# A change to a kernel

A Trainium2 kernel in raw Bass. Each change is traced through the code before it is run; then its result is given, and at the end why.

## The inputs

From the reference program:

~~~python
kernel_name = 'mk_xattn_seq_d2_seqx_r2_2a613f'
~~~

The reference program's inputs, by name, type and shape:

~~~text
x: float32 [2, 2048, 512]
ctx_1024: float32 [2, 77, 512]
mask_BxSxS2_ik0: int32 [2, 2048, 77]
L0_xattn_Wq: float32 [512, 512]
L0_xattn_bq: float32 [512]
L0_xattn_Wk: float32 [512, 512]
L0_xattn_bk: float32 [512]
L0_xattn_Wv: float32 [512, 512]
L0_xattn_bv: float32 [512]
L1_xattn_W_qkv: float32 [1536, 512]
L1_xattn_b_qkv: float32 [1536]
L1_xattn_W_o: float32 [512, 512]
L1_xattn_b_o: float32 [512]
L1_xattn_ln_gamma: float32 [512]
L1_xattn_ln_beta: float32 [512]
~~~

## The kernel

This version passes the check below. Parts that the changes do not touch are left out, as marked.

~~~python
from contextlib import ExitStack
import concourse.bass as bass
from concourse import mybir
F32 = mybir.dt.float32
F32R = mybir.dt.float32r
I32 = mybir.dt.int32
ALU = mybir.AluOpType
ACT = mybir.ActivationFunctionType
AX_X = mybir.AxisListType.X
BATCH, SEQ, DIM, KEYS = 2, 2048, 512, 77
HEADS = 16
HEAD_DIM = DIM // HEADS
P = 128
CH = DIM // P
GROUP_HEADS = P // HEAD_DIM
TILES = 4
BLOCK = TILES * P
BLOCKS = BATCH * SEQ // BLOCK
UNITS = BLOCKS * CH
GCOLS = GROUP_HEADS * KEYS
KC = 3
KROWS = -(-GCOLS // KC)
KSTART = [min(c * KROWS, GCOLS - KROWS) for c in range(KC)]
NEG = -1000000000.0
LN_EPS = 1e-05
SCALE = 1.0 / float(HEAD_DIM) ** 0.5
TURN = 2 * CH
FIRST = TURN
TURNS = 2
LOOP_END = FIRST + TURN * TURNS
SP_TURNS = 2
OUT_SHARE = [5, 5, 5, 8, 7, 8, 7, 4, 4, 4, 3, 0]
STEPS = UNITS + 6
def xattn_kernel(nc, xT, x, mask, ctxT, w0k, w0q, w0v, w1q, w1k, w1v, w1o, cols, rows, out):
    with ExitStack() as ctx:
        def sb(name, shape, dt=F32, stack=ctx):
            return stack.enter_context(nc.sbuf_tensor(name, shape, dt))
        def sem(name):
            return ctx.enter_context(nc.semaphore(name))
        with ExitStack() as prep:
            raw1 = sb("raw1", [P, CH, DIM], F32, prep)
            v1_h = sb("v1_h", [KEYS, BATCH, DIM], F32R, prep)
            v1_l = sb("v1_l", [KEYS, BATCH, DIM], F32R, prep)
            ctxT_sb = sb("ctxT_sb", [P, CH, BATCH * KEYS], F32, prep)
            v1T = sb("v1T", [P, CH, BATCH * KEYS], F32, prep)
            raw3 = sb("raw3", [P, CH, DIM], F32, prep)
            v0o = sb("v0o", [KEYS, BATCH, DIM], F32, prep)
            raw0 = sb("raw0", [P, CH, DIM], F32, prep)
            raw2 = sb("raw2", [P, CH, DIM], F32, prep)
            v0T = sb("v0T", [P, CH, BATCH * KEYS], F32, prep)
            k0T = sb("k0T", [P, CH, BATCH * KEYS], F32, prep)
# ... lines 52 to 62 left out
        wo_h = sb("wo_h", [P, CH, DIM], F32R)
        wo_l = sb("wo_l", [P, CH, DIM], F32R)
# ... lines 65 to 68 left out
        v0_h = sb("v0_h", [KEYS, BATCH, DIM], F32R)
        v0_l = sb("v0_l", [KEYS, BATCH, DIM], F32R)
# ... lines 71 to 93 left out
        rc = sb("rc", [P, 2, TILES, GROUP_HEADS])
        bn6 = sb("bn6", [P, TILES, 6])
        both = sb("both", [P, TILES, 3])
        diff = sb("diff", [P, TILES])
        within = sb("within", [P, TILES])
        between = sb("between", [P, TILES])
        ve = sb("ve", [P, TILES])
        rs = sb("rs", [P, TILES])
        nb = sb("nb", [P, TILES])
        bank = [ctx.enter_context(nc.psum_tensor(f"bank{n}", [P, 512], F32)) for n in range(8)]
        ps_q, ps_s, ps_t, ps_pv, ps_out, ps_0 = bank[0], bank[1:3], bank[3:5], bank[5], bank[6], bank[7]
        ld_ctx, ld_cols, ld_rows = sem("ld_ctx"), sem("ld_cols"), sem("ld_rows")
        ld_w0k, ld_w0q, ld_w0v, ld_w1q = sem("ld_w0k"), sem("ld_w0q"), sem("ld_w0v"), sem("ld_w1q")
        ld_w1k, ld_w1v, ld_w1o = sem("ld_w1k"), sem("ld_w1v"), sem("ld_w1o")
        ld_xT, ld_mask, ld_bo = sem("ld_xT"), sem("ld_mask"), sem("ld_bo")
        ld_x = [sem(f"ld_x{t}") for t in range(TILES)]
        vd_placed = sem("vd_placed")
        stored = [sem(f"stored{t}") for t in range(TILES)]
        mm_k0T, mm_a0, mm_c0, mm_v0T = sem("mm_k0T"), sem("mm_a0"), sem("mm_c0"), sem("mm_v0T")
        mm_v0, mm_u, mm_k1T, mm_v1T, mm_v1 = sem("mm_v0"), sem("mm_u"), sem("mm_k1T"), sem("mm_v1T"), sem("mm_v1")
        k0T_ready, v0T_ready, k1T_ready, v1T_ready = sem("k0T_ready"), sem("v0T_ready"), sem("k1T_ready"), sem("v1T_ready")
        wq_h_ready, wo_h_ready, u_h_ready, v1_h_ready = sem("wq_h_ready"), sem("wo_h_ready"), sem("u_h_ready"), sem("v1_h_ready")
        bk1_ready = sem("bk1_ready")
        a0_ready, c0_ready, bq0_ready, u_ready, v0o_ready = sem("a0_ready"), sem("c0_ready"), sem("bq0_ready"), sem("u_ready"), sem("v0o_ready")
        v0_h_ready, v0_ready, kd_h_ready, kd_ready = sem("v0_h_ready"), sem("v0_ready"), sem("kd_h_ready"), sem("kd_ready")
        v1_ready, wq_ready, wo_ready = sem("v1_ready"), sem("wq_ready"), sem("wo_ready")
        ident_zero, ident_ready, kd_zero, vd_zero, const_ready = sem("ident_zero"), sem("ident_ready"), sem("kd_zero"), sem("vd_zero"), sem("const_ready")
        q_done, s_done, t_done, pv_done, out_done = sem("q_done"), sem("s_done"), sem("t_done"), sem("pv_done"), sem("out_done")
# ... lines 122 to 132 left out
        def units(i, k):
            return TURN * i + k
        def tiles(i, k, t):
            return TILES * TURN * i + TILES * k + t
        def chunks(i, k, c):
            return KC * TURN * i + KC * k + c
        def blocks(i, b):
            return 2 * i + b
        def wait(eng, semaphore, count):
            if not (type(count) is int and count <= 0):
                eng.wait_ge(semaphore, count)
        def unit_exists(i, k):
            return type(i) is not int or 0 <= k < UNITS
        def block_exists(i, b):
            return type(i) is not int or 0 <= b < BLOCKS
        def run(eng, step):
            for k in range(FIRST):
                step(0, k)
            with eng.Fori(0, TURNS) as i:
                for k in range(FIRST, FIRST + TURN):
                    step(i, k)
            for k in range(LOOP_END, STEPS):
                step(0, k)
        def part3(a_h, a_l, b_h, b_l):
            return ((a_h, b_h), (a_l, b_h), (a_h, b_l))
        def f32(ap):
            return ap.bitcast(F32)
        def wide(ap, n):
            return ap.unsqueeze(2).to_broadcast([ap.shape[0], ap.shape[1], n])
        block = ctx.enter_context(nc.Block())
        @block.sync
        def _(sp):
            sp.dma_start(ctxT_sb[:], ctxT.rearrange("(c p) k -> p c k", p=P)).then_inc(ld_ctx, 16)
            sp.dma_start(raw0[:], w0k.rearrange("(c p) e -> p c e", p=P)).then_inc(ld_w0k, 16)
            sp.dma_start(raw1[:], w0q.rearrange("(c p) e -> p c e", p=P)).then_inc(ld_w0q, 16)
            sp.dma_start(x_raw[:].rearrange("p c t -> p (c t)"), xT[0, 0]).then_inc(ld_xT, 16)
            sp.dma_start(raw3[:], w0v.rearrange("(c p) e -> p c e", p=P)).then_inc(ld_w0v, 16)
            sp.dma_start(raw2[:], w1q.rearrange("(c p) e -> p c e", p=P)).then_inc(ld_w1q, 16)
            sp.wait_ge(mm_k0T, 2)
            sp.dma_start(raw0[:], w1k.rearrange("(c p) e -> p c e", p=P)).then_inc(ld_w1k, 16)
            sp.wait_ge(mm_a0, 2)
            sp.dma_start(raw1[:], w1v.rearrange("(c p) e -> p c e", p=P)).then_inc(ld_w1v, 16)
            sp.wait_ge(mm_v0T, 2)
            sp.dma_start(raw3[:], w1o.rearrange("(c p) e -> p c e", p=P)).then_inc(ld_w1o, 16)
            def next_inputs(i, b):
                if not block_exists(i, b + 1):
                    return
                j = i + (b + 1) // 2
                wait(sp, xl_ready, CH * blocks(i, b + 1))
                wait(sp, sel0_done, blocks(i, b + 1))
                sp.dma_start(x_raw[:].rearrange("p c t -> p (c t)"), xT[(b + 1) % 2, j]).then_inc(ld_xT, 16)
                sp.dma_start(mask_sb[:].rearrange("p t k -> p (t k)"), mask[(b + 1) % 2, j]).then_inc(ld_mask, 16)
            def load_rows(i, b, t):
                if not block_exists(i, b):
                    return
                wait(sp, stored[t], 16 * blocks(i, b))
                sp.dma_start(y[:, t, :], x[b % 2, TILES * (i + b // 2) + t]).then_inc(ld_x[t], 16)
            def store(i, b):
                if not block_exists(i, b):
                    return
                for t in range(TILES):
                    wait(sp, beta_done, TILES * blocks(i, b) + t + 1)
                    sp.dma_start(out[b % 2, i + b // 2, t], y[:, t, :]).then_inc(stored[t], 16)
                    if t > 0:
                        load_rows(i, b + 1, t - 1)
                load_rows(i, b + 1, TILES - 1)
            next_inputs(0, 0)
            sp.wait_ge(vd_zero, 2)
            sp.wait_ge(v1_h_ready, BATCH)
            sp.wait_ge(v1_ready, BATCH)
            for part, blocks_of in ((v1_h, vd_h), (v1_l, vd_l)):
                for c in range(KC):
                    done = KSTART[c] if c == 0 else KSTART[c - 1] + KROWS
                    while done < KSTART[c] + KROWS:
# ... lines 207 to 214 left out
                        done += m
            sp.wait_ge(v0o_ready, BATCH)
            sp.wait_ge(kd_ready, GROUP_HEADS)
            for t in range(TILES):
                load_rows(0, 0, t)
# ... lines 220 to 227 left out
            for t in range(TILES):
                sp.wait_ge(stored[t], 16 * BLOCKS)
        @block.gpsimd
        def _(pool):
            def x_rest(i, b, c):
                if not block_exists(i, b):
                    return
                wait(pool, xh_ready, CH * blocks(i, b) + c + 1)
                nc.gpsimd.tensor_tensor(x_l[:, c], x_raw[:, c], f32(x_h[:, c]), ALU.subtract).then_inc(xl_ready, 1)
            nc.gpsimd.memset(ident[:], 0.0).then_inc(ident_zero, 1)
            pool.wait_ge(ident_zero, 1)
            nc.gpsimd.affine_select(out=ident[:], in_=ident[:], compare_op=ALU.not_equal, fill=1.0, base=0,
                                    pattern=[[-1, P]], channel_multiplier=1).then_inc(ident_ready, 1)
            nc.gpsimd.memset(minus_half[:], -0.5).then_inc(const_ready, 1)
            for part in (kd_h, kd_l):
                nc.gpsimd.memset(f32(part[:]), 0.0).then_inc(kd_zero, 1)
            for c in range(CH):
                x_rest(0, 0, c)
            for part in (vd_h, vd_l):
                nc.gpsimd.memset(f32(part[:]), 0.0).then_inc(vd_zero, 1)
            def scale_probs(i, k, t):
                if not unit_exists(i, k):
                    return
                wait(pool, rcp_done, tiles(i, k, t) + 1)
                ap = prob[:, k % 2, t].rearrange("p (h k) -> p h k", k=KEYS)
                nc.gpsimd.tensor_tensor(ap, ap, wide(rc[:, k % 2, t], KEYS), ALU.mult).then_inc(prob_done, 1)
            def root(i, b, h):
                if not block_exists(i, b):
                    return
                own = slice(2 * h, 2 * h + 2)
                wait(pool, var_done, 2 * blocks(i, b) + h + 1)
                nc.gpsimd.tensor_tensor(rs[:, own], ve[:, own], minus_half[:, own], ALU.pow).then_inc(rs_done, 1)
            def affine(i, b, t):
                if not block_exists(i, b):
                    return
                m = TILES * blocks(i, b) + t
                wait(pool, z_done, m + 1)
                nc.gpsimd.tensor_tensor(y[:, t], y[:, t], rows_sb[:, 0], ALU.mult).then_inc(gamma_done, 1)
                wait(pool, gamma_done, m + 1)
                nc.gpsimd.tensor_tensor(y[:, t], y[:, t], rows_sb[:, 1], ALU.add).then_inc(beta_done, 1)
            def step(i, k):
                g, b = k % CH, k // CH
                scale_probs(i, k - 1, 3)
                if type(i) is int and k == 1:
                    for c in range(CH):
                        pool.wait_ge(wo_h_ready, c + 1)
                        nc.gpsimd.tensor_tensor(wo_l[:, c], raw3[:, c], f32(wo_h[:, c]), ALU.subtract).then_inc(wo_ready, 1)
                if g == 3:
                    x_rest(i, b + 1, 2)
                    x_rest(i, b + 1, 3)
                if g == 0:
                    affine(i, b - 2, 0)
                scale_probs(i, k, 0)
                if g == 0:
                    root(i, b - 2, 1)
                if g == 1:
                    affine(i, b - 2, 2)
                scale_probs(i, k, 1)
                if g == 3:
                    root(i, b - 1, 0)
                if g == 0:
                    affine(i, b - 2, 1)
                scale_probs(i, k, 2)
                if g == 2:
                    x_rest(i, b + 1, 0)
                    x_rest(i, b + 1, 1)
                if g == 1:
                    affine(i, b - 2, 3)
            pool.wait_ge(ld_rows, 16)
            pool.wait_ge(const_ready, 1)
            run(pool, step)
        @block.scalar
        def _(act):
            act.dma_start(cols_sb[:].rearrange("p a c -> p (a c)"), cols).then_inc(ld_cols, 16)
            act.dma_start(mask_sb[:].rearrange("p t k -> p (t k)"), mask[0, 0]).then_inc(ld_mask, 16)
            flat = rows.rearrange("(o n) -> o n", o=1)
            act.dma_start(bo_sb[:], flat[:, 2 * DIM:3 * DIM].to_broadcast([P, DIM])).then_inc(ld_bo, 16)
            act.dma_start(rows_sb[:].rearrange("p a d -> p (a d)"),
                          flat[:, 0:2 * DIM].to_broadcast([P, 2 * DIM])).then_inc(ld_rows, 16)
            def leave(banks, made, to, bias, ready, scale=1.0):
                for c in range(CH):
                    act.wait_ge(made, c // 2 + 1)
                    src = banks[c // 2][:, 0:2 * BATCH * KEYS].rearrange("p (e k) -> p e k", e=2)[:, c % 2]
                    nc.scalar.activation(to[:, c], src, ACT.Identity, bias=bias[:, c:c + 1], scale=scale).then_inc(ready, 1)
            def round_x(i, b, first, last):
                if not block_exists(i, b):
                    return
                wait(act, ld_xT, 16 * (blocks(i, b) + 1))
                wait(act, q_done, CH * blocks(i, b))
                for c in range(first, last):
                    nc.scalar.activation(x_h[:, c], x_raw[:, c], ACT.Copy).then_inc(xh_ready, 1)
            def exp0(i, b):
                if not block_exists(i, b):
                    return
                wait(act, sub0_done, blocks(i, b) + 1)
                wait(act, p0t_done, blocks(i, b))
                nc.scalar.activation(e0[:], m0[:], ACT.Exp).then_inc(exp0_done, 1)
            def round_p0(i, b):
                if not block_exists(i, b):
                    return
                wait(act, p0t_done, blocks(i, b) + 1)
                nc.scalar.activation(p0_h[:, b % 2], ps_0[0:KEYS, :], ACT.Copy).then_inc(p0h_ready, 1)
            def round_q(i, k):
                if not unit_exists(i, k):
                    return
                wait(act, q_done, units(i, k) + 1)
                nc.scalar.activation(q_h[:, k % 2], ps_q[:], ACT.Identity,
                                     bias=cols_sb[:, 3, k % CH:k % CH + 1]).then_inc(qh_ready, 1)
            act.wait_ge(ld_cols, 16)
            leave(bank[1:3], mm_k0T, k0T, cols_sb[:, 1], k0T_ready)
            round_x(0, 0, 0, CH)
            leave(bank[5:7], mm_v0T, v0T, cols_sb[:, 2], v0T_ready)
            exp0(0, 0)
            act.wait_ge(ld_w1q, 16)
            for c in range(CH):
                nc.scalar.activation(wq_h[:, c], raw2[:, c], ACT.Copy).then_inc(wq_h_ready, 1)
            act.wait_ge(bk1_ready, 1)
            leave(bank[1:3], mm_k1T, k1T, bk1_scaled, k1T_ready, scale=SCALE)
            for b in range(BATCH):
                act.wait_ge(mm_u, b + 1)
                nc.scalar.activation(u_h[:, b], bank[5 + b][0:KEYS, :], ACT.Copy).then_inc(u_h_ready, 1)
            round_p0(0, 0)
            round_q(0, 0)
            def exps(i, k, t):
                if not unit_exists(i, k):
                    return
                wait(act, max_done, tiles(i, k, t) + 1)
                for h in range(GROUP_HEADS):
                    own = slice(h * KEYS, (h + 1) * KEYS)
                    e = nc.scalar.activation(prob[:, k % 2, t, own], ps_s[t % 2][:, own], ACT.Exp, bias=mx[:, k % 2, t, h:h + 1])
                e.then_inc(exp_done, 1)
            def round_pt(i, k, c):
                if not unit_exists(i, k):
                    return
                if type(i) is int and k == 0 and c == 0:
                    act.wait_ge(vd_placed, 16 * 12)
                wait(act, t_done, chunks(i, k, c) + 1)
                nc.scalar.activation(pt_h[:, c], ps_t[c % 2][0:KROWS, :], ACT.Copy).then_inc(pth_ready, 1)
            def round_ct(i, k):
                if not unit_exists(i, k):
                    return
                wait(act, pv_done, units(i, k) + 1)
                nc.scalar.activation(ct_h[:, k // CH % 2, k % CH], ps_pv[:], ACT.Copy).then_inc(cth_ready, 1)
            def normalise(i, b, t):
                if not block_exists(i, b):
                    return
                wait(act, nb_done, 2 * blocks(i, b) + t // 2 + 1)
                nc.scalar.activation(y[:, t], y[:, t], ACT.Identity, bias=nb[:, t:t + 1],
                                     scale=rs[:, t:t + 1]).then_inc(z_done, 1)
            def step(i, k):
# ... lines 378 to 389 left out
                    normalise(i, b - 2, 3)
                    exp0(i, b + 1)
                round_pt(i, k - 1, 0)
                exps(i, k, 2)
                if type(i) is int and k == 0:
                    leave(bank[5:7], mm_v1T, v1T, cols_sb[:, 5], v1T_ready)
                round_q(i, k + 1)
                round_pt(i, k - 1, 1)
                if g == 2:
                    round_x(i, b + 1, 0, 2)
                exps(i, k, 3)
                if type(i) is int and k == 0:
                    for b in range(BATCH):
                        act.wait_ge(mm_v1, b + 1)
                        nc.scalar.activation(v1_h[:, b], bank[5 + b][0:KEYS, :], ACT.Copy).then_inc(v1_h_ready, 1)
                    act.wait_ge(ld_w1o, 16)
                    for c in range(CH):
                        nc.scalar.activation(wo_h[:, c], raw3[:, c], ACT.Copy).then_inc(wo_h_ready, 1)
                if g == 2:
                    round_x(i, b + 1, 2, CH)
                if g == 3:
                    normalise(i, b - 1, 0)
            run(act, step)
        @block.vector
        def _(dve):
            def layer0_scores(i, b):
                if not block_exists(i, b):
                    return
                n = blocks(i, b)
                v = slice(b % 2 * KEYS, (b % 2 + 1) * KEYS)
                wait(dve, l0_done, n + 1)
                nc.vector.tensor_tensor(m0[:], ps_0[:, 0:TILES * KEYS].rearrange("p (t k) -> p t k", k=KEYS),
                                        c0[:, v].unsqueeze(1).to_broadcast([P, TILES, KEYS]), ALU.add).then_inc(add0_done, 1)
                wait(dve, ld_mask, 16 * (n + 1))
                nc.vector.tensor_scalar(n0[:], mask_sb[:], 0.0, NEG, ALU.is_equal, ALU.mult).then_inc(neg0_done, 1)
                wait(dve, add0_done, n + 1)
                wait(dve, neg0_done, n + 1)
                nc.vector.scalar_tensor_tensor(out=m0[:], in0=n0[:], scalar=0.0, in1=m0[:],
                                               op0=ALU.is_equal, op1=ALU.mult).then_inc(kept0_done, 1)
                wait(dve, kept0_done, n + 1)
                nc.vector.tensor_tensor(m0[:], m0[:], n0[:], ALU.add).then_inc(sel0_done, 1)
                wait(dve, sel0_done, n + 1)
                nc.vector.reduce_max(stat0[:, 0], m0[:], AX_X).then_inc(max0_done, 1)
                wait(dve, max0_done, n + 1)
                nc.vector.tensor_tensor(m0[:], m0[:], wide(stat0[:, 0], KEYS), ALU.subtract).then_inc(sub0_done, 1)
            def layer0_probs(i, b):
                if not block_exists(i, b):
                    return
                n = blocks(i, b)
                wait(dve, exp0_done, n + 1)
                nc.vector.reduce_sum(stat0[:, 1], e0[:], AX_X).then_inc(sum0_done, 1)
                wait(dve, sum0_done, n + 1)
                nc.vector.reciprocal(stat0[:, 2], stat0[:, 1]).then_inc(rcp0_done, 1)
                wait(dve, rcp0_done, n + 1)
                nc.vector.tensor_tensor(e0[:], e0[:], wide(stat0[:, 2], KEYS), ALU.mult).then_inc(prob0_done, 1)
            def p0_rest(i, b):
                if not block_exists(i, b):
                    return
                wait(dve, p0h_ready, blocks(i, b) + 1)
                nc.vector.tensor_tensor(p0_l[:, b % 2], ps_0[0:KEYS, :], f32(p0_h[:, b % 2]),
                                        ALU.subtract).then_inc(p0l_ready, 1)
            def q_rest(i, k):
                if not unit_exists(i, k):
                    return
                wait(dve, qh_ready, units(i, k) + 1)
                nc.vector.scalar_tensor_tensor(out=q_l[:, k % 2], in0=ps_q[:], scalar=cols_sb[:, 3, k % CH:k % CH + 1],
                                               in1=f32(q_h[:, k % 2]), op0=ALU.add, op1=ALU.subtract).then_inc(ql_ready, 1)
            dve.wait_ge(ld_cols, 16)
            nc.vector.tensor_copy(bq0_wide[:], wide(cols_sb[:, 0], P)).then_inc(bq0_ready, 1)
            nc.vector.tensor_scalar(bk1_scaled[:], cols_sb[:, 4], SCALE, None, ALU.mult).then_inc(bk1_ready, 1)
            for h in range(2):
                dve.wait_ge(mm_a0, h + 1)
                nc.vector.tensor_copy(a0[:, 2 * h:2 * h + 2].rearrange("p c k -> p (c k)"),
                                      bank[3 + h][:, 0:2 * BATCH * KEYS]).then_inc(a0_ready, 1)
            dve.wait_ge(mm_c0, 1)
            nc.vector.tensor_copy(c0[:], ps_0[:, 0:BATCH * KEYS]).then_inc(c0_ready, 1)
            dve.wait_ge(c0_ready, 1)
            layer0_scores(0, 0)
            for c in range(CH):
                dve.wait_ge(wq_h_ready, c + 1)
                nc.vector.tensor_tensor(wq_l[:, c], raw2[:, c], f32(wq_h[:, c]), ALU.subtract).then_inc(wq_ready, 1)
            layer0_probs(0, 0)
            dve.wait_ge(kd_zero, 2)
            dve.wait_ge(k1T_ready, CH)
            for h in range(GROUP_HEADS):
                own, at = slice(h * HEAD_DIM, (h + 1) * HEAD_DIM), slice(h * KEYS, (h + 1) * KEYS)
                nc.vector.tensor_copy(kd_h[own, :, :, at],
                                      k1T[own].rearrange("p c (b k) -> p b c k", b=BATCH)).then_inc(kd_h_ready, 1)
            for h in range(GROUP_HEADS):
                own, at = slice(h * HEAD_DIM, (h + 1) * HEAD_DIM), slice(h * KEYS, (h + 1) * KEYS)
                dve.wait_ge(kd_h_ready, h + 1)
                nc.vector.tensor_tensor(kd_l[own, :, :, at], k1T[own].rearrange("p c (b k) -> p b c k", b=BATCH),
                                        f32(kd_h[own, :, :, at]), ALU.subtract).then_inc(kd_ready, 1)
            for b in range(BATCH):
                dve.wait_ge(u_h_ready, b + 1)
                nc.vector.tensor_tensor(u_l[:, b], bank[5 + b][0:KEYS, :], f32(u_h[:, b]), ALU.subtract).then_inc(u_ready, 1)
            p0_rest(0, 0)
            dve.wait_ge(ld_bo, 16)
            for b in range(BATCH):
                dve.wait_ge(mm_v0, b + 1)
                nc.vector.tensor_tensor(v0o[:, b], bank[3 + b][0:KEYS, :], bo_sb[0:KEYS], ALU.add).then_inc(v0o_ready, 1)
            q_rest(0, 0)
            def largest(i, k, t):
                if not unit_exists(i, k):
                    return
                wait(dve, s_done, tiles(i, k, t) + 1)
                nc.vector.reduce_max(mx[:, k % 2, t], ps_s[t % 2][:, 0:GCOLS].rearrange("p (h k) -> p h k", k=KEYS),
                                     AX_X, negate=True).then_inc(max_done, 1)
            def inverse_sums(i, k, t):
                if not unit_exists(i, k):
                    return
                wait(dve, exp_done, tiles(i, k, t) + 1)
                nc.vector.reduce_sum(sm[:, k % 2, t], prob[:, k % 2, t].rearrange("p (h k) -> p h k", k=KEYS),
                                     AX_X).then_inc(sum_done, 1)
                wait(dve, sum_done, tiles(i, k, t) + 1)
                nc.vector.reciprocal(rc[:, k % 2, t], sm[:, k % 2, t]).then_inc(rcp_done, 1)
            def pt_rest(i, k, c):
                if not unit_exists(i, k):
                    return
                wait(dve, pth_ready, chunks(i, k, c) + 1)
                nc.vector.tensor_tensor(pt_l[:, c], ps_t[c % 2][0:KROWS, :], f32(pt_h[:, c]),
                                        ALU.subtract).then_inc(ptl_ready, 1)
            def ct_rest(i, k):
                if not unit_exists(i, k):
                    return
                wait(dve, cth_ready, units(i, k) + 1)
                nc.vector.tensor_tensor(ct_l[:, k // CH % 2, k % CH], ps_pv[:], f32(ct_h[:, k // CH % 2, k % CH]),
                                        ALU.subtract).then_inc(ctl_ready, 1)
            def residual(i, b, t):
                if not block_exists(i, b):
                    return
                m = TILES * blocks(i, b) + t
                wait(dve, out_done, m + 1)
                wait(dve, ld_x[t], 16 * (blocks(i, b) + 1))
                nc.vector.tensor_tensor(y[:, t], ps_out[:], y[:, t], ALU.add).then_inc(y_done, 1)
            def statistics(i, b, t):
                if not block_exists(i, b):
                    return
                m = TILES * blocks(i, b) + t
                wait(dve, y_done, m + 1)
                nc.vector.bn_stats(bn6[:, t], y[:, t]).then_inc(bn_done, 1)
            def variance(i, b, h):
                if not block_exists(i, b):
                    return
                n, own = 2 * blocks(i, b) + h, slice(2 * h, 2 * h + 2)
                wait(dve, bn_done, 2 * (n + 1))
                nc.vector.tensor_tensor(both[:, own], bn6[:, own, 0:3], bn6[:, own, 3:6], ALU.add).then_inc(both_done, 1)
                nc.vector.tensor_tensor(diff[:, own], bn6[:, own, 1], bn6[:, own, 4], ALU.subtract).then_inc(diff_done, 1)
                wait(dve, both_done, n + 1)
                nc.vector.tensor_scalar(within[:, own], both[:, own, 2], 1.0 / DIM, LN_EPS,
                                        ALU.mult, ALU.add).then_inc(within_done, 1)
                wait(dve, diff_done, n + 1)
                nc.vector.scalar_tensor_tensor(out=between[:, own], in0=diff[:, own], scalar=0.25, in1=diff[:, own],
                                               op0=ALU.mult, op1=ALU.mult).then_inc(between_done, 1)
                wait(dve, within_done, n + 1)
                wait(dve, between_done, n + 1)
                nc.vector.tensor_tensor(ve[:, own], within[:, own], between[:, own], ALU.add).then_inc(var_done, 1)
            def offset(i, b, h):
                if not block_exists(i, b):
                    return
                own = slice(2 * h, 2 * h + 2)
                wait(dve, rs_done, 2 * blocks(i, b) + h + 1)
                nc.vector.scalar_tensor_tensor(out=nb[:, own], in0=both[:, own, 1], scalar=-0.5, in1=rs[:, own],
                                               op0=ALU.mult, op1=ALU.mult).then_inc(nb_done, 1)
            def step(i, k):
                g, b = k % CH, k // CH
                largest(i, k, 0)
                inverse_sums(i, k - 1, 3)
                pt_rest(i, k - 2, 2)
                if g == 0:
                    variance(i, b - 2, 1)
                if g == 1:
                    layer0_scores(i, b + 1)
                largest(i, k, 1)
                if g == 2:
                    residual(i, b - 1, 1)
                inverse_sums(i, k, 0)
                if g == 2:
                    statistics(i, b - 1, 1)
                if g == 3:
                    p0_rest(i, b + 1)
                largest(i, k, 2)
                inverse_sums(i, k, 1)
                ct_rest(i, k - 2)
                pt_rest(i, k - 1, 0)
                if g == 0:
                    offset(i, b - 2, 1)
                if g == 1:
                    layer0_probs(i, b + 1)
                if g == 2:
                    variance(i, b - 1, 0)
                if g == 3:
                    offset(i, b - 1, 0)
                q_rest(i, k + 1)
                largest(i, k, 3)
                if g > 0:
                    residual(i, b - 1, (0, 0, 2, 3)[g])
                inverse_sums(i, k, 2)
                pt_rest(i, k - 1, 1)
                if type(i) is int and k == 0:
                    for b in range(BATCH):
                        dve.wait_ge(v1_h_ready, b + 1)
                        nc.vector.tensor_tensor(v1_l[:, b], bank[5 + b][0:KEYS, :], f32(v1_h[:, b]), ALU.subtract).then_inc(v1_ready, 1)
                    for b in range(BATCH):
                        dve.wait_ge(v0o_ready, b + 1)
                        nc.vector.tensor_copy(v0_h[:, b], v0o[:, b]).then_inc(v0_h_ready, 1)
                    for b in range(BATCH):
                        dve.wait_ge(v0_h_ready, b + 1)
                        nc.vector.tensor_tensor(v0_l[:, b], v0o[:, b], f32(v0_h[:, b]), ALU.subtract).then_inc(v0_ready, 1)
                if g > 0:
                    statistics(i, b - 1, (0, 0, 2, 3)[g])
            run(dve, step)
        @block.tensor
        def _(pe):
            def project(banks, weights, moving, made):
                for e in range(CH):
                    for c in range(CH):
                        mm = nc.tensor.matmul(banks[e // 2][:, (e % 2) * BATCH * KEYS:(e % 2 + 1) * BATCH * KEYS],
                                              weights[:, c, e * P:(e + 1) * P], moving[:, c],
                                              start=(c == 0), stop=(c == CH - 1))
                    if e % 2:
                        mm.then_inc(made, 1)
            def to_rows(banks, src, made):
                for b in range(BATCH):
                    for e in range(CH):
                        mm = nc.tensor.transpose(banks[b][0:KEYS, e * P:(e + 1) * P],
                                                 src[:, e, b * KEYS:(b + 1) * KEYS], ident[:])
                    mm.then_inc(made, 1)
            def layer0(i, b, t):
                if not block_exists(i, b):
                    return
                if t == 0:
                    wait(pe, ld_xT, 16 * (blocks(i, b) + 1))
                    wait(pe, p0l_ready, blocks(i, b))
                for c in range(CH):
                    mm = nc.tensor.matmul(ps_0[:, t * KEYS:(t + 1) * KEYS], x_raw[:, c, t * P:(t + 1) * P],
                                          a0[:, c, b % 2 * KEYS:(b % 2 + 1) * KEYS],
                                          start=(c == 0), stop=(c == CH - 1))
                if t == TILES - 1:
                    mm.then_inc(l0_done, 1)
            def transpose0(i, b):
                if not block_exists(i, b):
                    return
                wait(pe, prob0_done, blocks(i, b) + 1)
                for t in range(TILES):
                    mm = nc.tensor.transpose(ps_0[0:KEYS, t * P:(t + 1) * P], e0[:, t], ident[:])
                mm.then_inc(p0t_done, 1)
            def query(i, k, first, last):
                if not unit_exists(i, k):
                    return
                b, g = k // CH, k % CH
                own = slice(g * P, (g + 1) * P)
                if first == 0:
                    wait(pe, ql_ready, units(i, k))
                for m in range(first, last):
                    if m < 2 * CH:
                        c = m // 2
                        if g == 0 and m % 2 == 0:
                            wait(pe, xh_ready, CH * blocks(i, b) + c + 1)
                        w, v = (wq_h, wq_l)[m % 2][:, c, own], x_h[:, c]
                    elif m < 3 * CH:
                        c = m - 2 * CH
                        if g == 0:
                            wait(pe, xl_ready, CH * blocks(i, b) + c + 1)
                        w, v = wq_h[:, c, own], x_l[:, c]
                    else:
                        if g == 0 and m == 3 * CH:
                            wait(pe, p0l_ready, blocks(i, b) + 1)
                        w, v = part3(u_h[:, b % 2, own], u_l[:, b % 2, own], p0_h[:, b % 2], p0_l[:, b % 2])[m - 3 * CH]
                    mm = nc.tensor.matmul(ps_q[:], w, v, start=(m == 0), stop=(m == 3 * CH + 2))
                if last == 3 * CH + 3:
                    mm.then_inc(q_done, 1)
            def scores(i, k, t):
                if not unit_exists(i, k):
                    return
                b, g = k // CH, k % CH
                if t == 0:
                    wait(pe, ql_ready, units(i, k) + 1)
                wait(pe, exp_done, tiles(i, k, t) - 1)
                own = slice(t * P, (t + 1) * P)
                for m, (w, v) in enumerate(part3(q_h[:, k % 2, own], q_l[:, k % 2, own], kd_h[:, b % 2, g], kd_l[:, b % 2, g])):
                    mm = nc.tensor.matmul(ps_s[t % 2][:, 0:GCOLS], w, v, start=(m == 0), stop=(m == 2))
                mm.then_inc(s_done, 1)
            def transposes(i, k, c):
                if not unit_exists(i, k):
                    return
                if c == 0:
                    wait(pe, prob_done, tiles(i, k, TILES))
                wait(pe, ptl_ready, chunks(i, k, c) - (0, 2, 1)[c])
                for t in range(TILES):
                    mm = nc.tensor.transpose(ps_t[c % 2][0:KROWS, t * P:(t + 1) * P],
                                             prob[:, k % 2, t, KSTART[c]:KSTART[c] + KROWS], ident[:])
                mm.then_inc(t_done, 1)
            def context(i, k, c):
                if not unit_exists(i, k):
                    return
                b, g = k // CH, k % CH
                if c == 0:
                    wait(pe, ctl_ready, units(i, k))
                wait(pe, ptl_ready, chunks(i, k, c) + 1)
                for m, (w, v) in enumerate(part3(vd_h[:, b % 2, g, c], vd_l[:, b % 2, g, c], pt_h[:, c], pt_l[:, c])):
                    mm = nc.tensor.matmul(ps_pv[:], w, v, start=(c == 0 and m == 0), stop=(c == KC - 1 and m == 2))
                if c == KC - 1:
                    mm.then_inc(pv_done, 1)
            def output(i, b, first, last):
                if not block_exists(i, b):
                    return
                for n in range(first, last):
                    t, m = divmod(n, 3 * CH + 3)
                    own = slice(t * P, (t + 1) * P)
                    if m == 0:
                        wait(pe, y_done, TILES * blocks(i, b) + t)
                    if m < 3:
                        w, v = part3(p0_h[:, b % 2, own], p0_l[:, b % 2, own], v0_h[:, b % 2], v0_l[:, b % 2])[m]
                    else:
                        c = m // 3 - 1
                        if t == 0 and m == 3 * CH:
                            wait(pe, ctl_ready, CH * (blocks(i, b) + 1))
                        w, v = part3(ct_h[:, b % 2, c, own], ct_l[:, b % 2, c, own], wo_h[:, c], wo_l[:, c])[m % 3]
                    mm = nc.tensor.matmul(ps_out[:], w, v, start=(m == 0), stop=(m == 3 * CH + 2))
                    if m == 3 * CH + 2:
                        mm.then_inc(out_done, 1)
            pe.wait_ge(ld_ctx, 16)
            pe.wait_ge(ld_w0k, 16)
            project(bank[1:3], raw0, ctxT_sb, mm_k0T)
            pe.wait_ge(ld_w0q, 16)
            pe.wait_ge(k0T_ready, CH)
            project(bank[3:5], raw1, k0T, mm_a0)
            pe.wait_ge(bq0_ready, 1)
            for c in range(CH):
                mm = nc.tensor.matmul(ps_0[:, 0:BATCH * KEYS], bq0_wide[:, c], k0T[:, c], start=(c == 0), stop=(c == CH - 1))
            mm.then_inc(mm_c0, 1)
            pe.wait_ge(ld_w0v, 16)
            project(bank[5:7], raw3, ctxT_sb, mm_v0T)
            pe.wait_ge(a0_ready, 2)
            pe.wait_ge(c0_ready, 1)
            for t in range(TILES):
                layer0(0, 0, t)
            pe.wait_ge(ld_w1k, 16)
            project(bank[1:3], raw0, ctxT_sb, mm_k1T)
            pe.wait_ge(v0T_ready, CH)
            pe.wait_ge(ident_ready, 1)
            to_rows(bank[3:5], v0T, mm_v0)
            pe.wait_ge(ld_w1q, 16)
            for b in range(BATCH):
                for c in range(CH):
                    mm = nc.tensor.matmul(bank[5 + b][0:KEYS, :], v0T[:, c, b * KEYS:(b + 1) * KEYS], raw2[:, c],
                                          start=(c == 0), stop=(c == CH - 1))
                mm.then_inc(mm_u, 1)
            transpose0(0, 0)
            pe.wait_ge(wq_ready, CH)
            query(0, 0, 0, 3 * CH)
# ... lines 742 to 744 left out
            def step(i, k):
                g, b = k % CH, k // CH
                def part(t):
                    if g == 0:
                        layer0(i, b + 1, t)
                    else:
                        s = TILES * (g - 1) + t
                        output(i, b - 1, sum(OUT_SHARE[:s]), sum(OUT_SHARE[:s + 1]))
                if type(i) is int and k == CH + 1:
                    pe.wait_ge(v0_ready, BATCH)
                    pe.wait_ge(wo_ready, CH)
                scores(i, k, 0)
                query(i, k + 1, 0, 5)
                context(i, k - 2, 1)
                part(0)
                scores(i, k, 1)
                context(i, k - 2, 2)
                query(i, k + 1, 5, 10)
                transposes(i, k - 1, 0)
                if type(i) is int and k == 0:
                    pe.wait_ge(ld_w1v, 16)
                    project(bank[5:7], raw1, ctxT_sb, mm_v1T)
                part(1)
                scores(i, k, 2)
                query(i, k + 1, 10, 15)
                transposes(i, k - 1, 1)
                part(2)
                scores(i, k, 3)
                transposes(i, k - 1, 2)
                if type(i) is int and k == 1:
                    pe.wait_ge(vd_placed, 16 * 12)
                context(i, k - 1, 0)
                part(3)
                if type(i) is int and k == 0:
                    pe.wait_ge(v1T_ready, CH)
                    to_rows(bank[5:7], v1T, mm_v1)
# ... lines 781 to 783 left out
def kernel(**inputs):
# ... lines 785 to 787 left out
    def arr(name):
        return np.asarray(inputs[name])
# ... lines 790 to 805 left out
    aps = {n[3:]: nc.dram_tensor(n, a.shape, mybir.dt.from_np(a.dtype), kind="ExternalInput").ap() for n, a in arrays.items()}
    out = nc.dram_tensor("out_0", (BATCH, SEQ, DIM), F32, kind="ExternalOutput").ap()
# ... lines 808 to 812 left out
~~~

## The check

Each version is built for the chip and then run in the instruction-level simulator with its race detector on. The run must end, and the outputs must be finite and agree with the reference within bounds. A version can fail by a data race, a semaphore race, a deadlock, NaN or inf, wrong values, a read of memory that it has not written, or a refusal by the build. The simulator fills memory that was never written with NaN and refuses most reads of bytes that still belong to an earlier tile.

## Change 1, to the kernel above

~~~diff
--- before.py
+++ after.py
@@ -163,8 +163,10 @@
         @block.sync
         def _(sp):
             sp.dma_start(ctxT_sb[:], ctxT.rearrange("(c p) k -> p c k", p=P)).then_inc(ld_ctx, 16)
-            sp.dma_start(raw0[:], w0k.rearrange("(c p) e -> p c e", p=P)).then_inc(ld_w0k, 16)
-            sp.dma_start(raw1[:], w0q.rearrange("(c p) e -> p c e", p=P)).then_inc(ld_w0q, 16)
+            for raw, w, loaded in ((raw0, w0k, ld_w0k), (raw1, w0q, ld_w0q)):
+                for h in range(2):
+                    own = slice(h * DIM // 2, (h + 1) * DIM // 2)
+                    sp.dma_start(raw[:, :, own], w.rearrange("(c p) e -> p c e", p=P)[:, :, own]).then_inc(loaded, 16)
             sp.dma_start(x_raw[:].rearrange("p c t -> p (c t)"), xT[0, 0]).then_inc(ld_xT, 16)
             sp.dma_start(raw3[:], w0v.rearrange("(c p) e -> p c e", p=P)).then_inc(ld_w0v, 16)
             sp.dma_start(raw2[:], w1q.rearrange("(c p) e -> p c e", p=P)).then_inc(ld_w1q, 16)
@@ -245,6 +247,9 @@
                 x_rest(0, 0, c)
             for part in (vd_h, vd_l):
                 nc.gpsimd.memset(f32(part[:]), 0.0).then_inc(vd_zero, 1)
+            def wo_rest(c):
+                pool.wait_ge(wo_h_ready, c + 1)
+                nc.gpsimd.tensor_tensor(wo_l[:, c], raw3[:, c], f32(wo_h[:, c]), ALU.subtract).then_inc(wo_ready, 1)
             def scale_probs(i, k, t):
                 if not unit_exists(i, k):
                     return
@@ -269,25 +274,29 @@
                 g, b = k % CH, k // CH
                 scale_probs(i, k - 1, 3)
                 if type(i) is int and k == 1:
-                    for c in range(CH):
-                        pool.wait_ge(wo_h_ready, c + 1)
-                        nc.gpsimd.tensor_tensor(wo_l[:, c], raw3[:, c], f32(wo_h[:, c]), ALU.subtract).then_inc(wo_ready, 1)
+                    wo_rest(0)
                 if g == 3:
                     x_rest(i, b + 1, 2)
                     x_rest(i, b + 1, 3)
                 if g == 0:
                     affine(i, b - 2, 0)
                 scale_probs(i, k, 0)
+                if type(i) is int and k == 1:
+                    wo_rest(1)
                 if g == 0:
                     root(i, b - 2, 1)
                 if g == 1:
                     affine(i, b - 2, 2)
                 scale_probs(i, k, 1)
+                if type(i) is int and k == 1:
+                    wo_rest(2)
                 if g == 3:
                     root(i, b - 1, 0)
                 if g == 0:
                     affine(i, b - 2, 1)
                 scale_probs(i, k, 2)
+                if type(i) is int and k == 1:
+                    wo_rest(3)
                 if g == 2:
                     x_rest(i, b + 1, 0)
                     x_rest(i, b + 1, 1)
@@ -428,6 +437,10 @@
                                                op0=ALU.is_equal, op1=ALU.mult).then_inc(kept0_done, 1)
                 wait(dve, kept0_done, n + 1)
                 nc.vector.tensor_tensor(m0[:], m0[:], n0[:], ALU.add).then_inc(sel0_done, 1)
+            def layer0_shift(i, b):
+                if not block_exists(i, b):
+                    return
+                n = blocks(i, b)
                 wait(dve, sel0_done, n + 1)
                 nc.vector.reduce_max(stat0[:, 0], m0[:], AX_X).then_inc(max0_done, 1)
                 wait(dve, max0_done, n + 1)
@@ -465,6 +478,7 @@
             nc.vector.tensor_copy(c0[:], ps_0[:, 0:BATCH * KEYS]).then_inc(c0_ready, 1)
             dve.wait_ge(c0_ready, 1)
             layer0_scores(0, 0)
+            layer0_shift(0, 0)
             for c in range(CH):
                 dve.wait_ge(wq_h_ready, c + 1)
                 nc.vector.tensor_tensor(wq_l[:, c], raw2[:, c], f32(wq_h[:, c]), ALU.subtract).then_inc(wq_ready, 1)
@@ -555,6 +569,10 @@
                 g, b = k % CH, k // CH
                 largest(i, k, 0)
                 inverse_sums(i, k - 1, 3)
+                if type(i) is int and k == 1:
+                    for b in range(BATCH):
+                        dve.wait_ge(v1_h_ready, b + 1)
+                        nc.vector.tensor_tensor(v1_l[:, b], bank[5 + b][0:KEYS, :], f32(v1_h[:, b]), ALU.subtract).then_inc(v1_ready, 1)
                 pt_rest(i, k - 2, 2)
                 if g == 0:
                     variance(i, b - 2, 1)
@@ -564,6 +582,15 @@
                 if g == 2:
                     residual(i, b - 1, 1)
                 inverse_sums(i, k, 0)
+                if type(i) is int and k == 0:
+                    for b in range(BATCH):
+                        dve.wait_ge(v0o_ready, b + 1)
+                        nc.vector.tensor_copy(v0_h[:, b], v0o[:, b]).then_inc(v0_h_ready, 1)
+                    for b in range(BATCH):
+                        dve.wait_ge(v0_h_ready, b + 1)
+                        nc.vector.tensor_tensor(v0_l[:, b], v0o[:, b], f32(v0_h[:, b]), ALU.subtract).then_inc(v0_ready, 1)
+                if g == 1:
+                    layer0_shift(i, b + 1)
                 if g == 2:
                     statistics(i, b - 1, 1)
                 if g == 3:
@@ -586,23 +613,15 @@
                     residual(i, b - 1, (0, 0, 2, 3)[g])
                 inverse_sums(i, k, 2)
                 pt_rest(i, k - 1, 1)
-                if type(i) is int and k == 0:
-                    for b in range(BATCH):
-                        dve.wait_ge(v1_h_ready, b + 1)
-                        nc.vector.tensor_tensor(v1_l[:, b], bank[5 + b][0:KEYS, :], f32(v1_h[:, b]), ALU.subtract).then_inc(v1_ready, 1)
-                    for b in range(BATCH):
-                        dve.wait_ge(v0o_ready, b + 1)
-                        nc.vector.tensor_copy(v0_h[:, b], v0o[:, b]).then_inc(v0_h_ready, 1)
-                    for b in range(BATCH):
-                        dve.wait_ge(v0_h_ready, b + 1)
-                        nc.vector.tensor_tensor(v0_l[:, b], v0o[:, b], f32(v0_h[:, b]), ALU.subtract).then_inc(v0_ready, 1)
                 if g > 0:
                     statistics(i, b - 1, (0, 0, 2, 3)[g])
             run(dve, step)
         @block.tensor
         def _(pe):
-            def project(banks, weights, moving, made):
+            def project(banks, weights, moving, made, loaded, halves):
                 for e in range(CH):
+                    if e % 2 == 0:
+                        pe.wait_ge(loaded, 16 * (e // 2 + 1 if halves else 1))
                     for c in range(CH):
                         mm = nc.tensor.matmul(banks[e // 2][:, (e % 2) * BATCH * KEYS:(e % 2 + 1) * BATCH * KEYS],
                                               weights[:, c, e * P:(e + 1) * P], moving[:, c],
@@ -710,23 +729,19 @@
                     if m == 3 * CH + 2:
                         mm.then_inc(out_done, 1)
             pe.wait_ge(ld_ctx, 16)
-            pe.wait_ge(ld_w0k, 16)
-            project(bank[1:3], raw0, ctxT_sb, mm_k0T)
-            pe.wait_ge(ld_w0q, 16)
+            project(bank[1:3], raw0, ctxT_sb, mm_k0T, ld_w0k, True)
             pe.wait_ge(k0T_ready, CH)
-            project(bank[3:5], raw1, k0T, mm_a0)
+            project(bank[3:5], raw1, k0T, mm_a0, ld_w0q, True)
             pe.wait_ge(bq0_ready, 1)
             for c in range(CH):
                 mm = nc.tensor.matmul(ps_0[:, 0:BATCH * KEYS], bq0_wide[:, c], k0T[:, c], start=(c == 0), stop=(c == CH - 1))
             mm.then_inc(mm_c0, 1)
-            pe.wait_ge(ld_w0v, 16)
-            project(bank[5:7], raw3, ctxT_sb, mm_v0T)
+            project(bank[5:7], raw3, ctxT_sb, mm_v0T, ld_w0v, False)
             pe.wait_ge(a0_ready, 2)
             pe.wait_ge(c0_ready, 1)
             for t in range(TILES):
                 layer0(0, 0, t)
-            pe.wait_ge(ld_w1k, 16)
-            project(bank[1:3], raw0, ctxT_sb, mm_k1T)
+            project(bank[1:3], raw0, ctxT_sb, mm_k1T, ld_w1k, False)
             pe.wait_ge(v0T_ready, CH)
             pe.wait_ge(ident_ready, 1)
             to_rows(bank[3:5], v0T, mm_v0)
@@ -762,8 +777,7 @@
                 query(i, k + 1, 5, 10)
                 transposes(i, k - 1, 0)
                 if type(i) is int and k == 0:
-                    pe.wait_ge(ld_w1v, 16)
-                    project(bank[5:7], raw1, ctxT_sb, mm_v1T)
+                    project(bank[5:7], raw1, ctxT_sb, mm_v1T, ld_w1v, False)
                 part(1)
                 scores(i, k, 2)
                 query(i, k + 1, 10, 15)
~~~

### Trace

1. The hunks, in order.
 - SP: raw0 and raw1 are each loaded by two column-half DMAs, both incrementing one semaphore (ld_w0k or ld_w0q) by 16.
 - Pool: `wo_rest(c)` replaces the loop of four at k==1, spread over that step (wo_l, raw3, wo_h, wo_ready).
 - DVE: `layer0_scores` is cut after sel0_done; the tail becomes `layer0_shift` (stat0, m0, max0_done, sub0_done). The prologue calls both.
 - DVE step: the v1_l loop moves from k==0 to k==1, ahead of pt_rest. The v0_h and v0_l loops move earlier in k==0. `layer0_shift(i, b + 1)` is called at g==1.
 - PE: `project` takes `loaded, halves` and waits inside; the call-site waits go.

2. Half loads. `own = slice(h * DIM // 2, (h + 1) * DIM // 2)` gives 0:256 and 256:512, so the halves are disjoint and cover DIM. In `project`, e=0,1 read columns 0:256 and e=2,3 read 256:512. The waits are 16 before e=0 and 32 before e=2. Both DMAs are on the SP queue with nothing between them. Can 16 be reached before the first half has landed? The Trainium skill's DMA page says that the engines finish independently and that two DMAs in flight on one semaphore can fill the count with the later one's early completions; a shared queue gives no completion order. So the wait for 16 is unsafe on silicon: a possible semaphore race, and with it an early read of raw0 or raw1. Whether the simulator's detector flags it for two DMAs of one queue cannot be read off the printed lines. The wait for 32 is sound.

3. Other `project` calls. With `halves` False the count is 16 at e=0 and again at e=2, from one DMA each for ld_w0v, ld_w1k and ld_w1v. For raw0, `sp.wait_ge(mm_k0T, 2)` precedes the w1k load, and mm_k0T reaches 2 only after e=3, which followed the wait for 32. raw1 is covered alike by mm_a0. Closed.

4. Pool's `wo_rest`. Calls 0, 1, 2, 3 come at k==1, each waiting wo_h_ready >= c+1. ACT produces these at k=0, so none depends on pool work of k==1. wo_ready still reaches 4, and PE waits for it at k == CH+1 = 5. Closed for counting. wo_l's placement relative to the closed prep stack depends partly on omitted lines.

5. Split of layer0. Prologue: scores(0,0), then shift(0,0), the same order as before. In the step, `layer0_scores` ends with sel0_done at n+1, and shift waits for n+1 before reading m0. inverse_sums between them touches sm and rc only. exp0 waits on sub0_done, produced by shift. If both calls receive the same block, this closes. The argument is `b + 1`, so the value of `b` needs checking.

6. v0o_ready is incremented twice in the DVE prologue, v0_h_ready by the two copies, and each v0_l waits for b+1 copies. No cycle arises. They now precede the v1 work; whether v0_h or v0_l reuses bytes of the closed prep stack that are still live rests on allocations that are partly left out, so an overlap cannot be judged. These loops also use `for b in range(BATCH)`, which leaves b = 1. Later uses in k==0: `offset(i, b - 2, 1)` receives -1 in place of -2, and block_exists is false for both. The other uses of b require g > 0. Harmless at k==0.

7. The v1_l loop at k==1. It sits after `g, b = k % CH, k // CH`, which gives g=1, b=0. Python's `for b in range(BATCH)` rebinds the step's own `b`; after the loop b = 1. Its waits are v1_h_ready >= 1 and >= 2, fed by ACT at k=0, so the loop itself ends. Is `b` read afterwards in this step? Yes: `if g == 1: layer0_scores(i, b + 1)` now receives block 2, where block 1 was due. BLOCKS is 8, so block 2 exists and is not skipped.

8. Running layer0_scores(0, 2): n = blocks(0, 2) = 2, and the first instruction waits l0_done >= 3. PE increments l0_done once per block: block 0 in the prologue, block 1 at k=0 (g=0, `layer0(i, b + 1, t)` with b=0). That makes 2. The third increment comes at PE step k=4, for block 2. DVE therefore stops in step k=1 until PE finishes step 4's layer0.

9. Can PE reach k=4? In step 1 DVE issued `largest(0,1,0)` before stopping, while `largest(0,1,1)` comes after the stop. That holds max_done at 5, since tiles(0,1,1)+1 = 6. ACT's exps(0,1,1) waits for max_done 6 and stops, so exp_done reaches at most 5. PE's scores(0,1,3) waits exp_done >= tiles(0,1,3) - 1 = 6. PE stops in step 1 at the latest. It cannot issue layer0 for block 2, whose own wait p0l_ready >= 2 also needs DVE's p0_rest for block 1 at k=3. The cycle is DVE on l0_done, PE on exp_done, ACT on max_done. No other printed instruction increments l0_done or max_done.

10. Other users of the corrupted b at k==1, had it gone on: layer0_shift and layer0_probs would take block 2, and residual and statistics with b-1 = 0 would run for block 0 before its output. These are secondary. At k==5 and in the loop steps the type(i) and k test skips the rebinding, so b is right there.

11. Weighing. Step 2's shared DMA semaphore comes earlier in time, but it needs the completions of the halves to interleave and the detector to object to a single-queue pair. Steps 7 to 9 hold on every schedule: the rebound `b` makes DVE wait for a third l0_done that PE cannot give. The forecast is a deadlock in step k=1, with a semaphore race as the main alternative.

Verdict before the run: it deadlocks (chance of passing: 2 in 100).

### Result

The version failed with a semaphore race.

~~~text
SemaphoreRace: PE (I-3440) waits for semaphore $103 ld_w0k >= 16, which can be met by SP (I-53) (incremented it to 16) and also by SP (I-54) (incremented it to 32): on hardware the wait may pass after either.
~~~

## Trying a fix

Step 2 found this: both halves of raw0 add 16 to $103 ld_w0k, so PE's wait (I-3440) for 16 can be met by SP's I-53 or I-54. Each half needs its own semaphore; ld_w0q has the same slip. Steps 7 to 9 name a second fault, mended too.

~~~diff
--- before.py
+++ after.py
@@ -106,4 +106,5 @@
         ld_w0k, ld_w0q, ld_w0v, ld_w1q = sem("ld_w0k"), sem("ld_w0q"), sem("ld_w0v"), sem("ld_w1q")
         ld_w1k, ld_w1v, ld_w1o = sem("ld_w1k"), sem("ld_w1v"), sem("ld_w1o")
+        ld_w0k_hi, ld_w0q_hi = sem("ld_w0k_hi"), sem("ld_w0q_hi")
         ld_xT, ld_mask, ld_bo = sem("ld_xT"), sem("ld_mask"), sem("ld_bo")
         ld_x = [sem(f"ld_x{t}") for t in range(TILES)]
@@ -164,8 +165,8 @@
         def _(sp):
             sp.dma_start(ctxT_sb[:], ctxT.rearrange("(c p) k -> p c k", p=P)).then_inc(ld_ctx, 16)
-            for raw, w, loaded in ((raw0, w0k, ld_w0k), (raw1, w0q, ld_w0q)):
+            for raw, w, loaded in ((raw0, w0k, (ld_w0k, ld_w0k_hi)), (raw1, w0q, (ld_w0q, ld_w0q_hi))):
                 for h in range(2):
                     own = slice(h * DIM // 2, (h + 1) * DIM // 2)
-                    sp.dma_start(raw[:, :, own], w.rearrange("(c p) e -> p c e", p=P)[:, :, own]).then_inc(loaded, 16)
+                    sp.dma_start(raw[:, :, own], w.rearrange("(c p) e -> p c e", p=P)[:, :, own]).then_inc(loaded[h], 16)
             sp.dma_start(x_raw[:].rearrange("p c t -> p (c t)"), xT[0, 0]).then_inc(ld_xT, 16)
             sp.dma_start(raw3[:], w0v.rearrange("(c p) e -> p c e", p=P)).then_inc(ld_w0v, 16)
@@ -571,7 +572,7 @@
                 inverse_sums(i, k - 1, 3)
                 if type(i) is int and k == 1:
-                    for b in range(BATCH):
-                        dve.wait_ge(v1_h_ready, b + 1)
-                        nc.vector.tensor_tensor(v1_l[:, b], bank[5 + b][0:KEYS, :], f32(v1_h[:, b]), ALU.subtract).then_inc(v1_ready, 1)
+                    for n in range(BATCH):
+                        dve.wait_ge(v1_h_ready, n + 1)
+                        nc.vector.tensor_tensor(v1_l[:, n], bank[5 + n][0:KEYS, :], f32(v1_h[:, n]), ALU.subtract).then_inc(v1_ready, 1)
                 pt_rest(i, k - 2, 2)
                 if g == 0:
@@ -622,5 +623,5 @@
                 for e in range(CH):
                     if e % 2 == 0:
-                        pe.wait_ge(loaded, 16 * (e // 2 + 1 if halves else 1))
+                        pe.wait_ge(loaded[e // 2] if halves else loaded, 16)
                     for c in range(CH):
                         mm = nc.tensor.matmul(banks[e // 2][:, (e % 2) * BATCH * KEYS:(e % 2 + 1) * BATCH * KEYS],
@@ -730,7 +731,7 @@
                         mm.then_inc(out_done, 1)
             pe.wait_ge(ld_ctx, 16)
-            project(bank[1:3], raw0, ctxT_sb, mm_k0T, ld_w0k, True)
+            project(bank[1:3], raw0, ctxT_sb, mm_k0T, (ld_w0k, ld_w0k_hi), True)
             pe.wait_ge(k0T_ready, CH)
-            project(bank[3:5], raw1, k0T, mm_a0, ld_w0q, True)
+            project(bank[3:5], raw1, k0T, mm_a0, (ld_w0q, ld_w0q_hi), True)
             pe.wait_ge(bq0_ready, 1)
             for c in range(CH):
~~~

Each half now has one DMA and one semaphore, so a count of 16 has one source. With `n` as loop variable, `layer0_scores` at k == 1 gets block 1 and waits for l0_done 2, which PE gives in step 0. Two semaphores are added, likely under the 256 on the core, of which some are reserved. The main risk is the v0_h copy, now ahead of the v1 work: its bytes may overlap a prep tensor still in use, depending on left-out allocations. Chance of passing: 77 in 100.

The patched version passed the check.

The run confirms that the patched version ends without the reported race; it was not run on a chip. The patch cures the fault for both `ld_w0k` and `ld_w0q`, and keeps the half loads and the early start of `project`; it uses two more semaphores. The rename to `n` was not tested alone, so the run does not prove that it was needed. The forecast's semaphore total and overlap risk are guesses at left-out lines.

## Why change 1 failed

The deciding rule is in the message and agrees with the Trainium skill's DMA page: two DMAs in flight on one semaphore can fill a count together, since the engines finish independently. Before the change, one DMA per semaphore protected these lines. A chip would be exposed too: the first matmuls could read columns 0:256 of `raw0` before they have landed.

The trace in hindsight. Step 11 went wrong. Step 2 had the cause, but left open whether the detector "flags it for two DMAs of one queue", and step 11 then ranked it below the deadlock. A semaphore race needs no unlucky interleaving to be reported, and PE meets this wait in its first `project`, long before step k=1.

The deadlock of steps 7 to 9 was not run, though its arithmetic holds. The patched version mends both faults at once, so its pass agrees with those steps without testing them.

Step 5 leaves out `largest(i, k, 1)`, which also lies between the two calls at g==1; it reads `ps_s` and writes `mx`, not `m0`. The step also says that `inverse_sums` touches `sm` and `rc` only, but it reads `prob` as well. Nothing follows from either slip.

Step 10 says that `residual` and `statistics` would run for block 0 before its output. That is false: `wait(dve, out_done, m + 1)` would hold DVE at `residual` until PE had made that output.

To carry over. When one load is split into several DMAs that keep one semaphore, check every wait below the full sum: with the DMAs in flight together, a partial count names no particular piece, even on one queue. Rank that by where the wait first runs, not by how likely a bad interleaving seems.
